# Linear cross-attention with residual, then a top-two mixture-of-experts layer

A Trainium2 kernel in raw Bass, and a series of changes to it. Each change is traced through the code, then its result is given.

The kernel takes 2048 rows in 16 tiles of 128 through a software pipeline of attention steps, in which the five engines run their own `step` functions and are ordered by counting semaphores. The vector engine adds the projected attention in `bank[3]` to `xb` (input plus output bias, written by gpsimd) to form `x2`, and gpsimd scatters each normalised row to the buckets of its two experts. During attention sync also loads the first two experts into the two halves of `raw`, and the vector engine and gpsimd split them into `w_hi` and `w_lo`. The vector engine then builds tables of tiles, experts and bucket rows, announced through `list_ready`. A second loop runs the expert layers tile by tile, refilling the halves of `raw` through `raw_loaded`, `raw_ready` and `expert_ready`, and adds the results into `out`.

## The inputs

The reference program's inputs, by name, type and shape:

~~~text
x: float32 [16, 128, 256]
ctx_2048: float32 [16, 128, 256]
mask_BxS2_ff1: float32 [16, 128]
L0_xattn_Wq: float32 [256, 256]
L0_xattn_bq: float32 [256]
L0_xattn_Wk: float32 [256, 256]
L0_xattn_bk: float32 [256]
L0_xattn_Wv: float32 [256, 256]
L0_xattn_bv: float32 [256]
L0_xattn_Wqf: float32 [64, 16]
L0_xattn_Wkf: float32 [64, 16]
L0_xattn_Wo: float32 [256, 256]
L0_xattn_bo: float32 [256]
L0_ffn_gate_w: float32 [256, 8]
L0_ffn_w1: float32 [8, 256, 896]
L0_ffn_w2: float32 [8, 896, 256]
L0_ffn_w3: float32 [8, 256, 896]
~~~

## The kernel

This version passes the check below. Parts that the changes do not touch are left out, as marked.

~~~python
from contextlib import ExitStack
import concourse.bass as bass
from concourse import mybir
P = 128
T, D = 2048, 256
NT = T // P
KD = D // P
NH, HD, FD = 16, 16, 64
HALF = NH * FD // KD
PAIRS = NH // 2
AUG = HD + 1
E, M = 8, 896
MB = M // P
MC = M // 2
ROW = D + 2
CAP = T + P
PAD_AT = E * CAP
X_CUT = (0, 3, 7, 11, NT)
SURE = 2 * T // P
ROUNDS = SURE // 4 + E // 4
TILES = 4 * ROUNDS + 2
W13, W2 = KD * M, MB * D
WALL = 2 * W13 + W2
PIECE = 2 * WALL // (NT - 4)
EPS = 1e-5
# ... lines 26 to 30 left out
ALU = mybir.AluOpType
ACT = mybir.ActivationFunctionType
AX = mybir.AxisListType
def build(nc, x, ctx, maskT, wqT, bq, wkT, bk, wvT, bv, bdq, bdk, woT, bo, gate, w1, w2, w3, out):
    bucket = nc.dram_tensor("bucket", [PAD_AT + P, ROW], F32, kind="Internal").ap()
    with ExitStack() as stack:
        def sb(name, shape, dt=F32):
            return stack.enter_context(nc.sbuf_tensor(name, shape, dt))
        def sem(name):
            return stack.enter_context(nc.semaphore(name))
        bank = [stack.enter_context(nc.psum_tensor(f"bank{i}", [P, 512], F32)) for i in range(8)]
# ... lines 42 to 73 left out
        kv = sb("kv", [P, PAIRS, 2 * AUG])
        den = sb("den", [P, NH])
        rden = sb("rden", [P, NH])
        att = sb("att", [P, NH, HD])
        attT_hi, attT_lo = sb("attT_hi", [P, KD, P], F32R), sb("attT_lo", [P, KD, P], F32R)
        xb = sb("xb", [P, D])
        x2 = sb("x2", [P, D])
        stats2 = sb("stats2", [P, 6])
        mv2 = sb("mv2", [P, 2])
        rs2 = sb("rs2", [P, 5])
        xn2 = sb("xn2", [P, D])
        rows = sb("rows", [P, 2, ROW])
        x2T = sb("x2T", [P, KD, P])
        neg_max = sb("neg_max", [P, 1])
        ex = sb("ex", [P, E])
        ex_sum = sb("ex_sum", [P, 1])
        inv_sum = sb("inv_sum", [P, 1])
        prob = sb("prob", [P, E])
        best = sb("best", [P, 8])
        best_i = sb("best_i", [P, 8], U32)
        best_f = sb("best_f", [P, 2])
        top_sum = sb("top_sum", [P, 1])
        inv_top = sb("inv_top", [P, 1])
        pick = sb("pick", [P, 2, E])
        chosen = sb("chosen", [P, E], BF16)
        counted = sb("counted", [P, E], BF16)
        slot_of = sb("slot_of", [P, E])
        picked = sb("picked", [P, 2, E])
        slot_f = sb("slot_f", [P, 2])
        slot = sb("slot", [P, 2], U32)
        steps = sb("steps", [1, E, NT])
# ... lines 105 to 158 left out
        def settle(eng):
            eng.sem_inc(gate_pass, 1)
        def steps_of_attention(eng, step, between=None):
            step(0)
            if between:
                between()
            step(1)
            step(2)
            with eng.Fori(3, NT - 3) as s:
                step(s)
            for s in range(NT - 3, NT + 3):
                step(s)
        def live(s, ahead):
            return not isinstance(s, int) or 0 <= s + ahead < NT
        def piece_of(s):
            return s - 2 if not isinstance(s, int) or 2 <= s < NT - 2 else None
        def rounds_of_mixture(eng, step):
            for t in range(8):
                step(t, t % 4)
            with eng.Fori(2, ROUNDS) as r:
                go = eng.value_load(tab_active[0:1, bass.ds(r, 1)], min_val=0, max_val=1)
                with eng.If(go):
                    for i in range(4):
                        step(4 * r + i, i)
        def tile_live(t, ahead):
            return not isinstance(t, int) or t + ahead >= 0
        def tiles_used(eng):
            return eng.value_load(tab_used[0:1, 0:1], min_val=0, max_val=4 * ROUNDS - SURE) + SURE
        def weight_rows(e):
            return (
                (0, W13, w1[e].rearrange("(k p) m -> p k m", p=P), M),
                (W13, W13, w3[e].rearrange("(k p) m -> p k m", p=P), M),
                (2 * W13, W2, w2[e].rearrange("(k p) m -> p k m", p=P), D),
            )
        block = stack.enter_context(nc.Block())
        @block.sync
        def _(sp):
            def load_expert(e, parts=slice(0, 3)):
                for at, n, src, width in weight_rows(e)[parts]:
                    dst = raw[:, (e % 2) * WALL + at:(e % 2) * WALL + at + n]
                    sp.dma_start(dst.rearrange("p (k m) -> p k m", m=width), src).then_inc(raw_loaded[e % 2], 16)
            for i, (a, b) in enumerate(zip(X_CUT, X_CUT[1:])):
                src = x[a * P:b * P, :].rearrange("(n p) d -> p n d", p=P)
                sp.dma_start(x_all[:, a * D:b * D].rearrange("p (n d) -> p n d", d=D), src).then_inc(x_loaded[i], 16)
                if i == 0:
                    sp.dma_start(c_in[:], ctx[0:P, :]).then_inc(c_loaded, 16)
            sp.dma_start(wo_s[:], woT.rearrange("(k p) n -> p k n", p=P)).then_inc(out_w_loaded, 16)
            sp.dma_start(gate_s[:], gate.rearrange("(k p) n -> p k n", p=P)).then_inc(out_w_loaded, 16)
            sp.dma_start(bo_s[:], bo.to_broadcast([P, D])).then_inc(out_w_loaded, 16)
            sp.wait_ge(consts_ready, 1)
            sp.dma_start(out[T:T + P, :], pad_rows[:, 0:D]).then_inc(x2_stored, 16)
            sp.dma_start(bucket[PAD_AT:PAD_AT + P, :], pad_rows[:]).then_inc(pads_stored, 16)
            def step(s):
                if live(s, 1):
                    sp.wait_ge(tr_done, s + 1)
                    sp.dma_start(c_in[:], ctx[bass.ds((s + 1) * P, P), :]).then_inc(c_loaded, 16)
                if live(s, -1):
                    sp.wait_ge(x2_ready, s)
                    sp.dma_start(out[bass.ds((s - 1) * P, P), :], x2[:]).then_inc(x2_stored, 16)
                if isinstance(s, int) and s < 3:
                    load_expert(0 if s < 2 else 1, slice(0, 2) if s == 0 else slice(2, 3) if s == 1 else slice(1, 3))
                    if s == 1:
                        load_expert(1, slice(0, 1))
            steps_of_attention(sp, step)
            sp.wait_ge(list_ready, 1)
            for e in range(E):
                n = sp.value_load(tab_count[0:1, e:e + 1], min_val=0, max_val=T)
                done = pad0_stored if e == 0 else pads_stored
                sp.dma_start(bucket[bass.ds(n + e * CAP, P), :], pad_rows[:]).then_inc(done, 16)
            for e in range(2, E):
                sp.wait_ge(expert_ready, max(2, e - 1))
                load_expert(e)
                sp.wait_ge(raw_loaded[e % 2], 48 * (e // 2 + 1))
                sp.sem_inc(raw_ready, 1)
        @block.gpsimd
        def _(pool):
            pool.memset(pad_rows[:], 0.0).then_inc(zeroed, 1)
            pool.memset(ident[:], 0.0).then_inc(zeroed, 1)
            pool.memset(before[:], 0.0).then_inc(zeroed, 1)
# ... lines 238 to 253 left out
            pool.iota(tile_no[:], pattern=[[1, TILES], [0, E]], base=0, channel_multiplier=0,
                      allow_small_or_imprecise_dtypes=True).then_inc(consts_ready, 1)
            def inverse_root(r, var, half, step_sem, done):
                pool.tensor_scalar(r[0], var, EPS, None, ALU.add).then_inc(step_sem, 1)
                pool.wait_ge(step_sem, done + 1)
                pool.tensor_tensor(r[1], r[0], half, ALU.pow).then_inc(step_sem, 1)
                pool.wait_ge(step_sem, done + 2)
                pool.tensor_tensor(r[2], r[1], r[1], ALU.mult).then_inc(step_sem, 1)
                pool.wait_ge(step_sem, done + 3)
                pool.tensor_tensor(r[3], r[2], r[0], ALU.mult).then_inc(step_sem, 1)
                pool.wait_ge(step_sem, done + 4)
                settle(pool)
                pool.tensor_scalar(r[2], r[3], -0.5, 1.5, ALU.mult, ALU.add).then_inc(step_sem, 1)
                pool.wait_ge(step_sem, done + 5)
                pool.tensor_tensor(r[4], r[1], r[2], ALU.mult).then_inc(step_sem, 1)
            def inverse_roots(a, b, done):
                pool.wait_ge(mv_ready, b)
                settle(pool)
                inverse_root([rs1[:, i, a:b] for i in range(5)], mv[:, a:b, 1], minus_half[:, a:b], rs1_step, done)
            def low_piece(at, n):
                return pool.tensor_tensor(w_lo[:, bass.ds(at, n)], raw[:, bass.ds(at, n)],
                                          w_hi[:, bass.ds(at, n)].bitcast(F32), ALU.subtract)
            def low_context(s):
                pool.wait_ge(c_hi_ready, s + 1)
                pool.tensor_tensor(c_lo[:], xcT[:, KD:2 * KD, :], c_hi[:].bitcast(F32), ALU.subtract).then_inc(c_lo_ready, 1)
            def step(s):
                if live(s, -3):
                    pool.wait_ge(rows_ready, s - 2)
                    pool.wait_ge(slot_ready, s - 2)
                    settle(pool)
                    for k in range(2):
                        pool.indirect_dma_start(out=bucket, out_offset=bass.IndirectOffsetOnAxis(ap=slot[:, k:k + 1], axis=0),
                                                in_=rows[:, k, :], in_offset=None).then_inc(scattered, 16)
                if live(s, 1):
                    low_context(s + 1)
                piece = piece_of(s)
                if piece is not None:
                    pool.wait_ge(hi_ready, s - 1)
                    last = low_piece(piece * PIECE, PIECE)
                    if isinstance(s, int) and s == NT - 3:
                        last.then_inc(expert_ready, 2)
                if live(s, -1):
                    pool.wait_ge(mv2_ready, s)
                    settle(pool)
                    inverse_root([rs2[:, i:i + 1] for i in range(5)], mv2[:, 1:2], minus_half[:, 0:1], rs2_step, 6 * (s - 1))
                if live(s, 0):
                    pool.tensor_tensor(xb[:], x_all[:, bass.ds(s * D, D)], bo_s[:], ALU.add).then_inc(xb_ready, 1)
            pool.wait_ge(consts_ready, 2)
            inverse_roots(0, X_CUT[1], 0)
            low_context(0)
            pool.wait_ge(out_w_loaded, 48)
            steps_of_attention(pool, step, lambda: inverse_roots(X_CUT[1], NT, 6))
            pool.wait_ge(x2_stored, 16 * (NT + 1))
            pool.wait_ge(list_ready, 6)
            settle(pool)
            def add(t, v):
                pool.wait_ge(y_ready, t + 1)
                if tile_live(t, -1):
                    pool.wait_ge(y_added, 16 * t)
                settle(pool)
                pool.indirect_dma_start(out=out, out_offset=bass.IndirectOffsetOnAxis(ap=meta[:, v, 0:1].bitcast(U32), axis=0),
                                        in_=y[:, v, :], in_offset=None, compute_op=ALU.add).then_inc(y_added, 16)
            def mix(t, u):
                if not tile_live(t, -1):
                    return
                first = pool.value_load(tab_first[0:1, bass.ds(t, 1)], min_val=0, max_val=1)
                def low_halves(parts):
                    with pool.If(first):
                        e = pool.value_load(tab_expert[0:1, bass.ds(t, 1)], min_val=1, max_val=E - 2)
                        at = pool.snap(((e + 1) % 2) * WALL)
                        for i in parts:
                            pool.wait_ge(hi_ready, 3 * e + (NT - 6 + i))
                            last = low_piece(at + i * W13, W13)
                        if i == 2:
                            last.then_inc(expert_ready, 1)
# ... lines 329 to 336 left out
        def _(pe):
            def transposes(s):
                pe.wait_ge(xn_ready, s + 1)
                pe.wait_ge(c_loaded, 16 * (s + 1))
                for i, src in enumerate((xn, c_in)):
                    for k in range(KD):
                        last = nc.tensor.transpose(bank[4][:, (KD * i + k) * P:(KD * i + k + 1) * P],
                                                   src[:, k * P:(k + 1) * P], ident[:])
                last.then_inc(tr_done, 1)
            def project(b, w, at, done):
                for h in range(KD):
                    for k in range(KD):
                        last = nc.tensor.matmul(bank[b][:, h * P:(h + 1) * P], w[:, k, h * P:(h + 1) * P],
                                                xcT[:, at + k, :], start=(k == 0), stop=(k == KD - 1))
                last.then_inc(done, 1)
            def query_features(h):
                for j in range(HALF // P):
                    last = nc.tensor.matmul(bank[h][:, j * P:(j + 1) * P], bdq_s[:, j * P:(j + 1) * P],
                                            qT[:, h, :], start=True, stop=True)
                last.then_inc(qf_done, 1)
            def halves_product(out_ap, lhs, rhs, start, stop):
                (a_hi, a_lo), (b_hi, b_lo) = lhs, rhs
                nc.tensor.matmul(out_ap, a_hi, b_hi, start=start, stop=False)
                nc.tensor.matmul(out_ap, a_hi, b_lo, start=False, stop=False)
                return nc.tensor.matmul(out_ap, a_lo, b_hi, start=False, stop=stop)
            def read(s, js):
                for j in js:
                    last = nc.tensor.matmul(bank[3][:, j * 2 * AUG:(j + 1) * 2 * AUG], qf[:, j * P:(j + 1) * P],
                                            kv[:, j, :], start=True, stop=True)
                return last
            def gather(s, js):
                for j in js:
                    last = nc.tensor.matmul(bank[2][:, j * 2 * AUG:(j + 1) * 2 * AUG], kf[:, j * P:(j + 1) * P],
                                            v_aug[:, 2 * j:2 * j + 2, :], start=True, stop=True)
                return last
            def step(s):
# ... lines 373 to 435 left out
                if live(s, -1):
                    pe.wait_ge(attT_lo_ready, s)
                    if isinstance(s, int) and s == 1:
                        pe.wait_ge(out_halves, 2)
                    for k in range(KD):
                        last = halves_product(bank[3][:, 0:D], (attT_hi[:, k, :], attT_lo[:, k, :]),
                                              (wo_hi[:, k, :], wo_lo[:, k, :]), k == 0, k == KD - 1)
                    last.then_inc(proj_done, 1)
                if live(s, 0):
                    pe.wait_ge(kf_ready, 2 * s + 2)
                    gather(s, range(PAIRS // 2, PAIRS)).then_inc(kv_done, 1)
            pe.wait_ge(consts_ready, 2)
            transposes(0)
            pe.wait_ge(kv_w_loaded, 64)
            pe.wait_ge(att_w_loaded, 80)
            pe.wait_ge(out_w_loaded, 48)
            pe.wait_ge(att_halves, 4)
            steps_of_attention(pe, step)
            pe.wait_ge(slot_ready, NT)
            nc.tensor.matmul(bank[4][:, 0:E], ones[:], counted[:], start=True, stop=True).then_inc(counts_done, 1)
            pe.wait_ge(list_ready, 6)
            def x_transposes(t, u):
                pe.wait_ge(x_in_loaded[u], 16 * (t // 4 + 1))
                for k in range(KD):
                    last = nc.tensor.transpose(bank[7][:, k * P:(k + 1) * P], x_in[:, u, k * P:(k + 1) * P], ident[:])
                last.then_inc(xT_done, 1)
            def slot_at(t):
                e = pe.value_load(tab_expert[0:1, bass.ds(t, 1)], min_val=0, max_val=E - 1)
                return e, pe.snap((e % 2) * WALL)
            def hidden(t):
                e, at = slot_at(t)
                pe.wait_ge(x_lo_ready, t + 1)
                pe.wait_ge(expert_ready, e + 1)
                for c in range(2):
                    for k in range(KD):
                        for part, stationary in enumerate((x_hi, x_lo)):
                            for b, of in ((c, 0), (2 + c, W13)):
                                for w in ((w_hi, w_lo) if part == 0 else (w_hi,)):
                                    last = nc.tensor.matmul(bank[b][:, 0:MC], stationary[:, k, :],
                                                            w[:, bass.ds(at + (of + k * M + c * MC), MC)],
                                                            start=(k == 0 and part == 0 and w is w_hi),
                                                            stop=(k == KD - 1 and part == 1))
                    last.then_inc(h_done, 1)
            def output(t):
# ... lines 480 to 483 left out
                for k in range(MB):
                    for part, stationary in enumerate((g_hi, g_lo)):
                        for w in ((w_hi, w_lo) if part == 0 else (w_hi,)):
                            last = nc.tensor.matmul(bank[6][:, 0:D], stationary[:, k, :],
                                                    w[:, bass.ds(at + (2 * W13 + k * D), D)],
                                                    start=(k == 0 and part == 0 and w is w_hi),
                                                    stop=(k == MB - 1 and part == 1))
                last.then_inc(y_done, 1)
            def mix(t, u):
                hidden(t)
                x_transposes(t + 1, (u + 1) % 4)
                if tile_live(t, -1):
                    output(t - 1)
                for k in range(MB):
                    if k in (0, MC // P):
                        pe.wait_ge(g_ready, 2 * t + (1 if k == 0 else 2))
                    b, at = (4, k) if k < 4 else (5, k - 4)
                    last = nc.tensor.transpose(bank[b][:, at * P:(at + 1) * P], g[:, k * P:(k + 1) * P], ident[:])
                    if k in (3, MB - 1):
                        last.then_inc(gT_done, 1)
# ... lines 504 to 507 left out
        def _(act):
            def evacuate_transposes(s):
                act.wait_ge(tr_done, s + 1)
                nc.scalar.copy(c_hi[:].rearrange("p k n -> p (k n)"), bank[4][:, KD * P:2 * KD * P])
                nc.scalar.copy(xcT[:].rearrange("p k n -> p (k n)"), bank[4][:]).then_inc(c_hi_ready, 1)
            def add_bias(b, dst, bias, done, ready, s):
                act.wait_ge(done, s + 1)
                for h in range(KD):
                    last = nc.scalar.activation(dst[:, h, :], bank[b][:, h * P:(h + 1) * P], ACT.Identity,
                                                bias=bias[:, h:h + 1])
                last.then_inc(ready, 1)
# ... lines 519 to 552 left out
            act.dma_start(bk_s[:], bk).then_inc(kv_w_loaded, 16)
            act.dma_start(bdk_s[:], bdk).then_inc(att_w_loaded, 16)
            act.dma_start(bv_s[:], bv.to_broadcast([P, D])).then_inc(kv_w_loaded, 16)
            act.dma_start(wq_s[:], wqT.rearrange("(k p) n -> p k n", p=P)).then_inc(att_w_loaded, 16)
            for dst, src in ((bq_s, bq), (mask_s, maskT), (bdq_s, bdq)):
                act.dma_start(dst[:], src).then_inc(att_w_loaded, 16)
            evacuate_transposes(0)
            act.wait_ge(kv_w_loaded, 64)
            act.wait_ge(att_w_loaded, 80)
            act.wait_ge(consts_ready, 2)
            steps_of_attention(act, step)
            def load(t, u):
                at = act.value_load(tab_row[0:1, bass.ds(t, 1)], min_val=0, max_val=PAD_AT)
                if tile_live(t, -4):
                    act.wait_ge(meta_ready, t - 3)
                act.dma_start(x_in[:, u, :], bucket[bass.ds(at, P), :]).then_inc(x_in_loaded[u], 16)
            def evacuate_x(t):
                act.wait_ge(xT_done, t + 1)
                nc.scalar.copy(x_hi[:].rearrange("p k n -> p (k n)"), bank[7][:, 0:D]).then_inc(x_hi_ready, 1)
            def evacuate_y(t, v):
                act.wait_ge(y_done, t + 1)
                if tile_live(t, -4):
                    act.wait_ge(y_added, 16 * (t - 3))
                nc.scalar.activation(y[:, v, :], bank[6][:, 0:D], ACT.Copy, scale=meta[:, v, 1:2]).then_inc(y_ready, 1)
# ... lines 577 to 590 left out
            act.wait_ge(pad0_stored, 16)
            act.wait_ge(list_ready, 6)
            load(0, 0)
            act.wait_ge(pads_stored, 16 * E)
# ... lines 595 to 603 left out
        def _(dve):
            def statistics(a, b):
                for n in range(a, b):
                    if n in X_CUT:
                        dve.wait_ge(x_loaded[X_CUT.index(n)], 16)
                    nc.vector.bn_stats(stats[:, n, :], x_all[:, n * D:(n + 1) * D]).then_inc(stats_ready, 1)
                for n in range(a, b):
                    dve.wait_ge(stats_ready, n + 1)
                    nc.vector.bn_aggr(mv[:, n, :], stats[:, n, :]).then_inc(mv_ready, 1)
            def normalise(s):
                nc.vector.tensor_scalar(xn[:], x_all[:, bass.ds(s * D, D)], mv[:, bass.ds(s, 1), 0:1].rearrange("p a b -> p (a b)"),
                                        rs1[:, 4, bass.ds(s, 1)], ALU.subtract, ALU.mult).then_inc(xn_ready, 1)
            def high_piece(at, n):
                nc.vector.tensor_copy(w_hi[:, bass.ds(at, n)], raw[:, bass.ds(at, n)]).then_inc(hi_ready, 1)
            def split_weights(done, *weights):
                for hi, lo, of in weights:
                    nc.vector.tensor_copy(hi, of).then_inc(done, 1)
                for i, (hi, lo, of) in enumerate(weights):
                    dve.wait_ge(done, i + 1)
                    nc.vector.tensor_tensor(lo, of, hi.bitcast(F32), ALU.subtract).then_inc(done, 1)
            statistics(0, X_CUT[1])
            dve.wait_ge(rs1_step, 6)
            normalise(0)
            dve.wait_ge(tr_done, 1)
            normalise(1)
            dve.wait_ge(kv_w_loaded, 64)
            dve.wait_ge(att_w_loaded, 80)
            split_weights(att_halves, (wv_hi, wv_lo, wv_s[:]), (bdk_hi[:], bdk_lo[:], bdk_s[:]))
            dve.wait_ge(consts_ready, 2)
            def slots(s):
                n = 3 * (s - 3)
                dve.wait_ge(rank_done, s - 2)
                nc.vector.tensor_tensor(slot_of[:], bank[4][:, 0:E], expert_base[:], ALU.add).then_inc(slot_step, 1)
                nc.vector.tensor_tensor(counted[:], counted[:], chosen[:], ALU.add)
                dve.wait_ge(slot_step, n + 1)
                nc.vector.tensor_tensor(picked[:], slot_of[:].rearrange("p (o e) -> p o e", o=1).to_broadcast([P, 2, E]),
                                        pick[:], ALU.mult).then_inc(slot_step, 1)
                dve.wait_ge(slot_step, n + 2)
                nc.vector.tensor_reduce(slot_f[:], picked[:], AX.X, ALU.add).then_inc(slot_step, 1)
                dve.wait_ge(slot_step, n + 3)
                nc.vector.tensor_copy(slot[:], slot_f[:]).then_inc(slot_ready, 1)
            def attend(s):
                dve.wait_ge(qkv_done, s)
                o = bank[3][:, 0:NH * AUG].rearrange("p (h c) -> p h c", c=AUG)
                nc.vector.tensor_scalar(den[:].rearrange("p (h o) -> p h o", o=1), o[:, :, HD:AUG], 1e-8, None,
                                        ALU.add).then_inc(den_step, 1)
                dve.wait_ge(den_step, 2 * s - 1)
                nc.vector.reciprocal(rden[:], den[:]).then_inc(den_step, 1)
                dve.wait_ge(den_step, 2 * s)
                nc.vector.tensor_tensor(att[:], o[:, :, 0:HD], rden[:].rearrange("p (h o) -> p h o", o=1).to_broadcast([P, NH, HD]),
                                        ALU.mult).then_inc(att_ready, 1)
            def best_two(s):
# ... lines 656 to 665 left out
                nc.vector.max_index(best_i[:], best[:], prob[:]).then_inc(top_step, 1)
                nc.vector.tensor_tensor(top_sum[:], best[:, 0:1], best[:, 1:2], ALU.add).then_inc(top_step, 1)
            def choices(s):
                n = 8 * (s - 2)
# ... lines 670 to 682 left out
                nc.vector.tensor_copy(rows[:, :, D:D + 1].rearrange("p k o -> p (k o)").bitcast(U32),
                                      token_id[:, bass.ds(s - 2, 1)].to_broadcast([P, 2]))
                dve.wait_ge(top_step, n + 8)
                nc.vector.tensor_tensor(chosen[:], pick[:, 0, :], pick[:, 1, :], ALU.add).then_inc(chosen_ready, 1)
            def step(s):
                if live(s, 0):
                    dve.wait_ge(v_done, s + 1)
                    nc.vector.tensor_tensor(v_aug[:, :, 0:HD], bank[6][:, 0:D].rearrange("p (h d) -> p h d", d=HD),
                                            bv_s[:].rearrange("p (h d) -> p h d", d=HD), ALU.add).then_inc(v_ready, 1)
                if live(s, -3):
                    slots(s)
                if live(s, 0):
                    dve.wait_ge(kT_ready, s + 1)
                    for h in range(KD):
                        last = nc.vector.scalar_tensor_tensor(out=kT_lo[:, h, :], in0=bank[0][:, h * P:(h + 1) * P],
                                                              scalar=bk_s[:, h:h + 1], in1=kT_hi[:, h, :].bitcast(F32),
                                                              op0=ALU.add, op1=ALU.subtract)
                    last.then_inc(kT_lo_ready, 1)
                piece = piece_of(s)
                if piece is not None:
                    dve.wait_ge(raw_loaded[0 if isinstance(s, int) and s == 2 else 1], 48)
                    high_piece(piece * PIECE, PIECE)
                if live(s, 2):
                    dve.wait_ge(tr_done, s + 2)
                    if isinstance(s, int) and s + 2 == X_CUT[1]:
                        dve.wait_ge(rs1_step, 12)
                    normalise(s + 2)
                for h in range(KD):
                    if live(s, 0):
                        dve.wait_ge(kf_done, 2 * s + (h + 1))
                        nc.vector.tensor_scalar(kf[:, h * HALF:(h + 1) * HALF], bank[5 + h][:], 0.0,
                                                mask_s[:, bass.ds(s, 1)], ALU.max, ALU.mult).then_inc(kf_ready, 1)
                    if h == 0 and live(s, -2):
                        dve.wait_ge(logits_done, s - 1)
                        nc.vector.tensor_reduce(neg_max[:], bank[7][:, 0:E], AX.X, ALU.max, negate=True).then_inc(max_ready, 1)
                if live(s, -1):
# ... lines 719 to 721 left out
                if live(s, -1):
                    dve.wait_ge(attT_ready, s)
                    nc.vector.tensor_tensor(attT_lo[:].rearrange("p k n -> p (k n)"), bank[7][:, 0:D],
                                            attT_hi[:].rearrange("p k n -> p (k n)").bitcast(F32), ALU.subtract).then_inc(attT_lo_ready, 1)
                    dve.wait_ge(proj_done, s)
                    dve.wait_ge(xb_ready, s)
                    if live(s, -2):
                        dve.wait_ge(x2_stored, 16 * s)
                    nc.vector.tensor_tensor(x2[:], bank[3][:, 0:D], xb[:], ALU.add).then_inc(x2_ready, 1)
                    dve.wait_ge(x2_ready, s)
                    nc.vector.bn_stats(stats2[:], x2[:]).then_inc(stats2_ready, 1)
# ... lines 733 to 737 left out
                if live(s, -1):
# ... lines 739 to 741 left out
                    nc.vector.tensor_scalar(xn2[:], x2[:], mv2[:, 0:1], rs2[:, 4:5],
                                            ALU.subtract, ALU.mult).then_inc(xn2_ready, 1)
            def between():
                statistics(X_CUT[1], NT)
                dve.wait_ge(out_w_loaded, 48)
                split_weights(out_halves, (wo_hi, wo_lo, wo_s[:]))
            steps_of_attention(dve, step, between)
            done = [0]
            def link(ins):
                done[0] += 1
                ins.then_inc(list_step, 1)
                dve.wait_ge(list_step, done[0])
            def wide(a):
                return a.rearrange("a (o e) -> a o e", o=1).to_broadcast([1, TILES, E])
            dve.wait_ge(counts_done, 1)
            link(nc.vector.tensor_copy(n_row[:], bank[4][0:1, 0:E]))
            nc.vector.tensor_copy(tab_count[:], n_row[:]).then_inc(list_ready, 1)
            link(nc.vector.tensor_tensor(more[:], n_row[:].rearrange("a (e o) -> a e o", o=1).to_broadcast([1, E, NT]),
                                         steps[:], ALU.is_gt))
# ... lines 761 to 767 left out
            link(nc.vector.tensor_scalar(used[:, 1:2], used[:, 0:1], 4.0, -float(SURE), ALU.mult, ALU.add))
            nc.vector.tensor_copy(tab_active[:], active[:]).then_inc(list_ready, 1)
            nc.vector.tensor_copy(tab_used[:], used[:, 1:2]).then_inc(list_ready, 1)
            link(nc.vector.tensor_tensor(past[:], tile_no[:], wide(ends[:, 3, :]), ALU.is_ge))
            link(nc.vector.tensor_reduce(lists[:, 0, :], past[:], AX.X, ALU.add))
            link(nc.vector.tensor_scalar(lists[:, 1, :], lists[:, 0, :], float(E - 1), None, ALU.min))
            nc.vector.tensor_copy(tab_expert[:], lists[:, 1, :]).then_inc(list_ready, 1)
            link(nc.vector.tensor_scalar(n_tiles[:], ends[:, 0, :], -float(P), float(CAP), ALU.mult, ALU.add))
            link(nc.vector.tensor_tensor(skip[:], past[:], wide(n_tiles[:]), ALU.mult))
# ... lines 777 to 779 left out
            link(nc.vector.tensor_scalar(lists[:, 3, :], lists[:, 3, :], float(PAD_AT), None, ALU.min))
            nc.vector.tensor_copy(tab_row[:], lists[:, 3, :]).then_inc(list_ready, 1)
            link(nc.vector.memset(lists[:, 4, 0:1], 0.0))
            link(nc.vector.tensor_tensor(lists[:, 4, 1:TILES], lists[:, 1, 1:TILES], lists[:, 1, 0:TILES - 1], ALU.subtract))
            link(nc.vector.tensor_scalar(lists[:, 2, :], lists[:, 1, :], float(E - 1), None, ALU.is_lt))
            link(nc.vector.tensor_tensor(lists[:, 4, :], lists[:, 4, :], lists[:, 2, :], ALU.mult))
            nc.vector.tensor_copy(tab_first[:], lists[:, 4, :]).then_inc(list_ready, 1)
            dve.wait_ge(list_ready, 6)
            def split_x(t, u):
                dve.wait_ge(x_hi_ready, t + 1)
                nc.vector.tensor_tensor(x_lo[:].rearrange("p k n -> p (k n)"), bank[7][:, 0:D],
                                        x_hi[:].rearrange("p k n -> p (k n)").bitcast(F32), ALU.subtract).then_inc(x_lo_ready, 1)
                if tile_live(t, -4):
                    dve.wait_ge(y_added, 16 * (t - 3))
                nc.vector.tensor_copy(meta[:, u, :].bitcast(U32), x_in[:, u, D:ROW].bitcast(U32)).then_inc(meta_ready, 1)
            def mix(t, u):
                for c in range(2):
                    dve.wait_ge(silu_ready, 2 * t + (c + 1))
                    nc.vector.tensor_tensor(g[:, c * MC:(c + 1) * MC], bank[2 + c][:, 0:MC], silu[:, c, :],
                                            ALU.mult).then_inc(g_ready, 1)
                split_x(t + 1, (u + 1) % 4)
                for i, (b, n) in enumerate(((4, 4), (5, MB - 4))):
                    dve.wait_ge(g_hi_ready, 2 * t + (i + 1))
                    last = nc.vector.tensor_tensor(g_lo[:, 4 * i:4 * i + n, :].rearrange("p k n -> p (k n)"),
                                                   bank[b][:, 0:n * P],
                                                   g_hi[:, 4 * i:4 * i + n, :].rearrange("p k n -> p (k n)").bitcast(F32),
                                                   ALU.subtract)
                last.then_inc(g_lo_ready, 1)
                if tile_live(t, -1):
                    first = dve.value_load(tab_first[0:1, bass.ds(t, 1)], min_val=0, max_val=1)
                    with dve.If(first):
                        e = dve.value_load(tab_expert[0:1, bass.ds(t, 1)], min_val=1, max_val=E - 2)
                        dve.wait_ge(y_done, t)
                        dve.wait_ge(raw_ready, e)
                        settle(dve)
                        at = dve.snap(((e + 1) % 2) * WALL)
                        for i in range(3):
                            high_piece(at + i * W13, W13)
            split_x(0, 0)
            rounds_of_mixture(dve, mix)
def kernel(**inputs):
    import numpy as np
    import concourse.bacc as bacc
    from concourse.bass_utils import run_bass_kernel_spmd as run
    def block_diagonal(w):
        wide = np.zeros((P, HALF), w.dtype)
        for h in range(P // HD):
            wide[h * HD:(h + 1) * HD, h * FD:(h + 1) * FD] = w.T
        return wide
    i = {k: np.asarray(v) for k, v in inputs.items()}
    a = {
        "x": i["x"].reshape(T, D), "ctx": i["ctx_2048"].reshape(T, D), "maskT": i["mask_BxS2_ff1"].T,
        "wqT": i["L0_xattn_Wq"].T, "bq": i["L0_xattn_bq"].reshape(KD, P).T,
        "wkT": i["L0_xattn_Wk"].T, "bk": i["L0_xattn_bk"].reshape(KD, P).T,
        "wvT": i["L0_xattn_Wv"].T, "bv": i["L0_xattn_bv"].reshape(1, D),
        "bdq": block_diagonal(i["L0_xattn_Wqf"]), "bdk": block_diagonal(i["L0_xattn_Wkf"]),
        "woT": i["L0_xattn_Wo"].T, "bo": i["L0_xattn_bo"].reshape(1, D),
        "gate": i["L0_ffn_gate_w"], "w1": i["L0_ffn_w1"], "w2": i["L0_ffn_w2"], "w3": i["L0_ffn_w3"],
# ... lines 838 to 840 left out
    args = [nc.dram_tensor(k, v.shape, mybir.dt.from_np(v.dtype), kind="ExternalInput").ap() for k, v in a.items()]
    args.append(nc.dram_tensor("out_rows", (T + P, D), F32, kind="ExternalOutput").ap())
# ... lines 843 to 846 left out
~~~

## The check

Each version is built for the chip and then run in the instruction-level simulator with its race detector on. The run must end, and the outputs must be finite and agree with the reference within bounds. A version can fail by a data race (a PSUM bank conflict among them), a semaphore race, a deadlock, NaN or inf, wrong values, a read of memory that it has not written, or a refusal by the build. The simulator fills memory that was never written with NaN and refuses most reads of bytes that still belong to an earlier tile.

## Change 1, to the kernel above

~~~diff
--- before.py
+++ after.py
@@ -219,6 +219,10 @@
                     load_expert(0 if s < 2 else 1, slice(0, 2) if s == 0 else slice(2, 3) if s == 1 else slice(1, 3))
                     if s == 1:
                         load_expert(1, slice(0, 1))
+                    if s == 2:
+                        for e in range(2):
+                            sp.wait_ge(raw_loaded[e], 48)
+                            sp.sem_inc(raw_ready, 1)
             steps_of_attention(sp, step)
             sp.wait_ge(list_ready, 1)
             for e in range(E):
@@ -292,12 +296,12 @@
                     last = low_piece(piece * PIECE, PIECE)
                     if isinstance(s, int) and s == NT - 3:
                         last.then_inc(expert_ready, 2)
+                if live(s, 0):
+                    pool.tensor_tensor(xb[:], x_all[:, bass.ds(s * D, D)], bo_s[:], ALU.add).then_inc(xb_ready, 1)
                 if live(s, -1):
                     pool.wait_ge(mv2_ready, s)
                     settle(pool)
                     inverse_root([rs2[:, i:i + 1] for i in range(5)], mv2[:, 1:2], minus_half[:, 0:1], rs2_step, 6 * (s - 1))
-                if live(s, 0):
-                    pool.tensor_tensor(xb[:], x_all[:, bass.ds(s * D, D)], bo_s[:], ALU.add).then_inc(xb_ready, 1)
             pool.wait_ge(consts_ready, 2)
             inverse_roots(0, X_CUT[1], 0)
             low_context(0)
@@ -700,7 +704,7 @@
                     last.then_inc(kT_lo_ready, 1)
                 piece = piece_of(s)
                 if piece is not None:
-                    dve.wait_ge(raw_loaded[0 if isinstance(s, int) and s == 2 else 1], 48)
+                    dve.wait_ge(raw_ready, 1 if isinstance(s, int) and s == 2 else 2)
                     high_piece(piece * PIECE, PIECE)
                 if live(s, 2):
                     dve.wait_ge(tr_done, s + 2)
@@ -810,7 +814,7 @@
                     with dve.If(first):
                         e = dve.value_load(tab_expert[0:1, bass.ds(t, 1)], min_val=1, max_val=E - 2)
                         dve.wait_ge(y_done, t)
-                        dve.wait_ge(raw_ready, e)
+                        dve.wait_ge(raw_ready, e + 2)
                         settle(dve)
                         at = dve.snap(((e + 1) % 2) * WALL)
                         for i in range(3):
~~~

The change has sync report the first two experts' loads through `raw_ready`, makes the vector engine wait on that semaphore with shifted counts, and moves the `xb` addition ahead of the wait on `mv2_ready`. Two things are to be checked: whether every `raw_ready` threshold matches the expert read from `raw`, and whether each write of `xb` follows the vector engine's read of the previous tile's `xb`.

By step 2 sync has issued 48 on each `raw_loaded`, and it then raises `raw_ready` to 2; expert `k` from 2 up raises it to `k + 1`. So `e + 2` covers expert `e + 1`, and 1 and 2 cover the first two experts. The counts match, but the order does not: sync's step 2 passes `sp.wait_ge(x2_ready, s)`, a count of 2, before its first `raw_ready` increment, while the vector engine's step 2 waits for that increment before it writes the second `x2`. That is a circle in step 2.

Step 1 comes sooner. There gpsimd writes tile 1 into `xb` with two waits on other engines since its write of tile 0: `mv_ready` 16, from `between`, and `c_hi_ready` 3 in `low_context(2)`, which goes back through `tr_done` 3 to `normalise(2)` in the vector engine's step 0. The vector engine reads tile 0's `xb` in its step 1, where `dve.wait_ge(xb_ready, s)` asks for 1, met since gpsimd's step 0. No printed wait holds tile 1's write until that read, so tile 0's sum can take tile 1's rows.

Verdict: it fails with a data race.

Result: the version failed with a data race.

~~~text
RaceCondition: Single-core race (core 0)
READ(xb) without proper synchronization with prior op WRITE(xb) which is Pool instruction #38, but this READ is only synchronized with Pool instructions through #36.
Prior Instruction I-346 :  PL TensorTensor out=[dt.float32@xb_set:[[256, 128], [1, 256]]] in=[dt.float32@x_all_set+256:[[4096, 128], [1, 256]], dt.float32@bo_s_set:[[256, 128], [1, 256]]] op=AluOpType.add  update:S[xb_ready]++1
Current Instruction I-5746 : DVE TensorTensor wait:S[xb_ready]>=1 out=[dt.float32@x2_set:[[256, 128], [1, 256]]] in=[dt.float32@bank3_set:[[512, 128], [1, 256]], dt.float32@xb_set:[[256, 128], [1, 256]]] op=AluOpType.add  update:S[x2_ready]++1
~~~

## Change 2, to the kernel above

~~~diff
--- before.py
+++ after.py
@@ -448,18 +448,18 @@
             transposes(0)
             pe.wait_ge(kv_w_loaded, 64)
             pe.wait_ge(att_w_loaded, 80)
-            pe.wait_ge(out_w_loaded, 48)
             pe.wait_ge(att_halves, 4)
             steps_of_attention(pe, step)
             pe.wait_ge(slot_ready, NT)
             nc.tensor.matmul(bank[4][:, 0:E], ones[:], counted[:], start=True, stop=True).then_inc(counts_done, 1)
-            pe.wait_ge(list_ready, 6)
             def x_transposes(t, u):
                 pe.wait_ge(x_in_loaded[u], 16 * (t // 4 + 1))
                 for k in range(KD):
                     last = nc.tensor.transpose(bank[7][:, k * P:(k + 1) * P], x_in[:, u, k * P:(k + 1) * P], ident[:])
                 last.then_inc(xT_done, 1)
             def slot_at(t):
+                if isinstance(t, int) and t == 0:
+                    return 0, 0
                 e = pe.value_load(tab_expert[0:1, bass.ds(t, 1)], min_val=0, max_val=E - 1)
                 return e, pe.snap((e % 2) * WALL)
             def hidden(t):
~~~

The change removes the tensor engine's waits on `out_w_loaded` and `list_ready`, and makes `slot_at` return constants for tile 0 instead of loading from `tab_expert`. Two things are to be checked: whether another wait orders the load of `gate_s` before the tensor engine's first read of it, and whether the tables are complete before the tensor engine's first `value_load` from `tab_expert` or `tab_active`.

`gate_s` is the second of three loads that each add 16 to `out_w_loaded`. The vector engine's `between` waits for 48 there before `split_weights(out_halves, (wo_hi, wo_lo, wo_s[:]))`, whose two instructions raise `out_halves` to 2. The tensor engine's step 1 keeps `pe.wait_ge(out_halves, 2)` ahead of its first projection into `bank[3]`. Routing scores of tile 0 need `x2`, which is added from that bank after `proj_done` 1, so `gate_s` has landed by then.

Six copies raise `list_ready`, and `dve.wait_ge(list_ready, 6)` stands ahead of `split_x(0, 0)`, the first to raise `x_lo_ready`. With 0, 0 returned for tile 0, `hidden(0)` loads no table and stops at `pe.wait_ge(x_lo_ready, t + 1)`. The loads of `tab_expert` in `hidden(1)`, and of `tab_active` after eight tiles, follow that wait in program order.

The constants fit the schedule: tile 0's rows load after `pad0_stored`, which is expert 0's padding alone, and `tab_first` is set to 0 for tile 0.

Verdict: it passes the check.

Result: the version passed the check.

## Change 3, to the kernel above

~~~diff
--- before.py
+++ after.py
@@ -86,6 +86,7 @@
         x2T = sb("x2T", [P, KD, P])
         neg_max = sb("neg_max", [P, 1])
         ex = sb("ex", [P, E])
+        silu_first = sb("silu_first", [P, 1])
         ex_sum = sb("ex_sum", [P, 1])
         inv_sum = sb("inv_sum", [P, 1])
         prob = sb("prob", [P, E])
@@ -202,6 +203,9 @@
                 sp.dma_start(x_all[:, a * D:b * D].rearrange("p (n d) -> p n d", d=D), src).then_inc(x_loaded[i], 16)
                 if i == 0:
                     sp.dma_start(c_in[:], ctx[0:P, :]).then_inc(c_loaded, 16)
+                    sp.dma_start(bdk_s[:], bdk).then_inc(att_w_loaded, 16)
+                    sp.dma_start(wq_s[:], wqT.rearrange("(k p) n -> p k n", p=P)).then_inc(att_w_loaded, 16)
+                    sp.dma_start(bdq_s[:], bdq).then_inc(att_w_loaded, 16)
             sp.dma_start(wo_s[:], woT.rearrange("(k p) n -> p k n", p=P)).then_inc(out_w_loaded, 16)
             sp.dma_start(gate_s[:], gate.rearrange("(k p) n -> p k n", p=P)).then_inc(out_w_loaded, 16)
             sp.dma_start(bo_s[:], bo.to_broadcast([P, D])).then_inc(out_w_loaded, 16)
~~~

The change allocates a buffer `silu_first` and adds sync-queue loads of `bdk_s`, `wq_s` and `bdq_s` that also increment `att_w_loaded`. Two things are to be checked: whether reaching 80 on `att_w_loaded` still means that every attention weight has landed, and whether all DMA writes to `bdk_s`, `wq_s` and `bdq_s` are ordered against each other and before the reads.

The scalar queue already issues five loads on `att_w_loaded`: `bdk_s`, `wq_s`, `bq_s`, `mask_s` and `bdq_s`, 16 each, so 80 stood for all five. Sync's three make 128. The tensor, scalar and vector engines still wait for 80, and sync's 48 with 32 from the scalar queue meet that while `bq_s` and `mask_s` are in flight.

`bdk_s` is now written by `sp.dma_start(bdk_s[:], bdk)` and by `act.dma_start(bdk_s[:], bdk)`, on two queues. The Trainium skill's DMA page says that neither a queue nor an engine orders dependent DMAs; only a wait on the completion semaphore does. The printed scalar code waits on `att_w_loaded` only at `act.wait_ge(att_w_loaded, 80)`, behind all its own loads. The two writes of `bdk_s` are unordered, and so are those of `wq_s` and `bdq_s`.

The double write comes before the short count, since 80 needs 32 from scalar loads and `bdk_s` is the first of those issued. Equal bytes make the double write harmless on a chip; the short count is not.

Verdict: it fails with a data race.

Result: the version failed with a data race.

~~~text
RaceCondition: Single-core race (core 0)
WRITE(bdk_s) without proper synchronization with prior op WRITE(bdk_s) that updates att_w_loaded to 16, but this WRITE only waited on att_w_loaded >= 0. Both are SDMA packets (numbered per (queue, engine) ring, over the whole run, in the order their producers registered them): prior is packets on HWDGE queue of SP (qSPDynamicHW) engines 0,1,2,3,4,5,6,7,8,9,10,11,12,13,14,15 (#2 on engine 0); current is packets on HWDGE queue of Activation (qActDynamicHW) engines 0,1,2,3,4,5,6,7,8,9,10,11,12,13,14,15 (#3 on engine 0): different DMA queues, and nothing but a waited semaphore orders packets acros [cut]
[cut]
~~~

## Change 4, to the kernel above

~~~diff
--- before.py
+++ after.py
@@ -219,6 +219,10 @@
                     load_expert(0 if s < 2 else 1, slice(0, 2) if s == 0 else slice(2, 3) if s == 1 else slice(1, 3))
                     if s == 1:
                         load_expert(1, slice(0, 1))
+                    if s == 2:
+                        for e in range(2):
+                            sp.wait_ge(raw_loaded[e], 48)
+                            sp.sem_inc(raw_ready, 1)
             steps_of_attention(sp, step)
             sp.wait_ge(list_ready, 1)
             for e in range(E):
~~~

The change makes sync, at step 2 of attention, wait for both `raw_loaded` semaphores to reach 48 and increment `raw_ready` once for each. Two things are to be checked: whether sync's waits at step 2 can be met by loads already issued, and whether `dve.wait_ge(raw_ready, e)` in `mix` still holds the vector engine until expert `e + 1` is in `raw`.

By step 2 sync has issued three loads for each of the first two experts: expert 0's in steps 0 and 1, expert 1's in steps 1 and 2. At 16 each, both `raw_loaded` semaphores reach 48 with no other engine's help, so the new waits end. They leave `raw_ready` at 2.

Sync's later loop adds 1 after each expert `k` from 2 to 7 has landed, so the count then stands at `k + 1`, where it was `k - 1`. At the first tile of expert `e`, `mix` copies expert `e + 1` out of `raw`, which takes a count of `e + 2`, yet the line asks for `e`.

At `e` = 1 the wait for 1 has been met since attention. Expert 2 goes to the half at 0, and `dve.wait_ge(y_done, t)` says nothing of its loads. The vector engine has waited for `raw_loaded[0]` only up to 48, which is expert 0; expert 2's loads raise it to 64, 80 and 96. The first `high_piece` therefore reads `raw` unordered against expert 2's first load.

Verdict: it fails with a data race.

Result: the version failed with a data race.

~~~text
RaceCondition: Single-core race (core 0)
READ(raw) without proper synchronization with prior op WRITE(raw) that updates raw_loaded0 to 64, but this READ only waited on raw_loaded0 >= 48. The prior op is SDMA packets on HWDGE queue of SP (qSPDynamicHW) engines 0,1,2,3,4,5,6,7,8,9,10,11,12,13,14,15 (#55 on engine 0).
Prior Instruction I-250 :  SP DMACopy wait:S[expert_ready]>=2 out=[dt.float32@raw_set:[[10752, 128], [896, 2], [1, 896]]] in=[dt.float32@in_w1_set+458752:[[896, 128], [114688, 2], [1, 896]]] queue=qSPDynamicHW mode=Copy oob_is_err=True cce_op=AluOpType.bypass single_packet=False ant_dge_precooked=True  update:S[raw_loaded0]+=16
Current Instruction I-6513 : DVE TensorCopy out=[dt.float32r@w_hi_set:R[DVE_tmp_6524][[10752, 128], [1, 1792]]] in=[dt.float32@raw_set:R[DVE_tmp_6522][[10752, 128], [1, 1792]]]  update:S[hi_ready]++1
~~~

## Change 5, to the kernel above

~~~diff
--- before.py
+++ after.py
@@ -219,6 +219,10 @@
                     load_expert(0 if s < 2 else 1, slice(0, 2) if s == 0 else slice(2, 3) if s == 1 else slice(1, 3))
                     if s == 1:
                         load_expert(1, slice(0, 1))
+                    if s == 2:
+                        for e in range(2):
+                            sp.wait_ge(raw_loaded[e], 48)
+                            sp.sem_inc(raw_ready, 1)
             steps_of_attention(sp, step)
             sp.wait_ge(list_ready, 1)
             for e in range(E):
@@ -810,7 +814,7 @@
                     with dve.If(first):
                         e = dve.value_load(tab_expert[0:1, bass.ds(t, 1)], min_val=1, max_val=E - 2)
                         dve.wait_ge(y_done, t)
-                        dve.wait_ge(raw_ready, e)
+                        dve.wait_ge(raw_ready, e + 2)
                         settle(dve)
                         at = dve.snap(((e + 1) % 2) * WALL)
                         for i in range(3):
~~~

The change makes sync increment `raw_ready` once for each of the first two experts after waiting for their loads, and raises the vector engine's threshold in `mix` from `e` to `e + 2`. Two things are to be checked: whether `raw_ready` at `e + 2` means that expert `e + 1` is in `raw`, and whether sync's waits on `raw_loaded` at step 2 can be met by loads already issued.

Sync's step 2 brings `raw_ready` to 2, one for each of experts 0 and 1. Its later loop adds 1 for each `k` from 2 to 7, after `sp.wait_ge(raw_loaded[e % 2], 48 * (e // 2 + 1))`, so the count after expert `k` is `k + 1`. That wait asks for everything issued so far to that half; for expert 2 it is 96. In `mix` the vector engine copies expert `e + 1` from `raw`, and its count is `e + 2`: 3 for expert 2 at `e` = 1, and 8 for expert 7 at `e` = 6, the last that `max_val=E - 2` allows. The total reaches 8, so every threshold is met and none early.

At step 2 the waits ask for 48 on each half. Expert 0's loads were issued as two in step 0 and one in step 1, expert 1's as one in step 1 and two in step 2, just above the new lines. Three times 16 is 48. These loads are already on the queue, and in attention the vector engine waits on `raw_loaded`, not on `raw_ready`, so no circle forms.

Verdict: it passes the check.

Result: the version passed the check.
